# A change to a kernel

A Trainium2 kernel in raw Bass. Each change is traced through the code before it is run; then its result is given, and at the end why.

## The inputs

The reference program's inputs, by name, type and shape:

~~~text
x: float32 [4, 512, 256]
ctx_1024: float32 [4, 512, 256]
g_xattn: float32 [1]
g_ffn: float32 [1]
L0_xattn_Wq: float32 [256, 256]
L0_xattn_bq: float32 [256]
L0_xattn_Wk: float32 [256, 256]
L0_xattn_bk: float32 [256]
L0_xattn_Wv: float32 [256, 256]
L0_xattn_bv: float32 [256]
L0_xattn_Wo: float32 [256, 256]
L0_xattn_bo: float32 [256]
L0_ffn_w_router: float32 [256, 8]
L0_ffn_fc1_w: float32 [8, 256, 512]
L0_ffn_fc2_w: float32 [8, 256, 256]
L0_ffn_gate_w: float32 [256, 512]
L0_ffn_up_w: float32 [256, 512]
L0_ffn_down_w: float32 [512, 256]
~~~

## The kernel

This version passes the check below. Parts that the changes do not touch are left out, as marked.

~~~python
from contextlib import ExitStack
import concourse.bass as bass
from concourse import mybir
P = 128
ALU = mybir.AluOpType
ACT = mybir.ActivationFunctionType
AX = mybir.AxisListType
F32 = mybir.dt.float32
BF16 = mybir.dt.bfloat16
U32 = mybir.dt.uint32
I32 = mybir.dt.int32
def flamingo_layer(nc, x, ctxT, g_xattn, g_ffn, WqT, bq, WkT, bk, WvT, bv, WoT, bo,
                   w_router, fc1_w, fc2_w, gate_w, up_w, down_w, out):
    B, S, D = x.shape
    H = 16
    DK = D // H
    T = B * S
    NT = T // P
    TB = S // P
    DC = D // P
    E = fc1_w.shape[0]
    I2 = fc1_w.shape[2]
    IE = I2 // 2
    ISH = gate_w.shape[1]
    IC = ISH // P
    G = 4
# ... lines 27 to 29 left out
    Q_PART = [0, 1, 2, 0, 1, 0]
    K_PART = [0, 0, 0, 1, 1, 2]
    KS = TERMS * DK
    KM = KS + 2
# ... lines 34 to 48 stand in the diff
    token_y = nc.dram_tensor("token_y", (2 * T + SLOTS * P, D), F32, kind="Internal").ap()
    with ExitStack() as stack:
        def sb(name, shape, dt=F32):
            return stack.enter_context(nc.sbuf_tensor(name, shape, dt))
        def sem(name):
            return stack.enter_context(nc.semaphore(name))
        def sems(name, n):
            return [sem(f"{name}{i}") for i in range(n)]
        ident = sb("ident", [P, P])
        before = sb("before", [P, P])
        ones = sb("ones", [P, P])
        W = {n: sb(f"w_{n}", [P, DC, D]) for n in "qkvo"}
# ... lines 61 to 65 left out
        fc2 = sb("fc2", [P, IE // P, E, D])
# ... lines 67 to 74 left out
        X = sb("X", [P, NT, D])
        CH = sb("CH", [P, NT, DT])
        ZERO = sb("ZERO", [P, DT])
# ... lines 78 to 82 left out
        R1 = sb("R1", [P, 8192])
        R2 = sb("R2", [P, 8192])
        R3 = sb("R3", [P, 8192])
        R4 = sb("R4", [P, NT * VROW + 1024])
        PS = stack.enter_context(nc.psum_tensor("PS", [P, 8, 512], F32))
        fc1 = R3[:, :].rearrange("p (c e n) -> p c e n", c=DC, e=E)
        XN = R2[:, 0:2048].rearrange("p (s t d) -> p s t d", s=2, t=TB)
        XNT = R2[:, 2048:4096].rearrange("p (s c n) -> p s c n", s=2, c=DC)
        CT = R2[:, 4096:6144].rearrange("p (s c n) -> p s c n", s=2, c=DC)
# ... lines 92 to 96 left out
        PT = R2[:, :].rearrange("p (k h n) -> p k h n", k=TB, h=G)
        VA = R4[:, 0:NT * VROW].rearrange("p (t w) -> p t w", t=NT)
        OT = [R4[:, NT * VROW + 512 * i:NT * VROW + 512 * (i + 1)] for i in range(2)]
# ... lines 100 to 103 left out
        H2T = R1[:, 0:4096].rearrange("p (c n) -> p c n", c=DC)
        SG = R2[:, 4096:5120].rearrange("p (s n) -> p s n", s=2)
        HS = R1[:, 4096:8192].rearrange("p (s c n) -> p s c n", s=2, c=IC)
        XG = R4[:, 3072:3072 + UN * DT].rearrange("p (s d) -> p s d", s=UN)
        XGT = R4[:, 768:1536].rearrange("p (s d) -> p s d", s=UN)
        HE = R4[:, 1536:2304].rearrange("p (s d) -> p s d", s=UN)
# ... lines 110 to 115 stand in the diff
        ix8 = sb("ix8", [P, NT, 8], U32)
# ... lines 117 to 123 stand in the diff
        PRE = sb("PRE", [P, NT + 1, E])
        RK = sb("RK", [P, TB, E])
        PM = sb("PM", [P, NT, 2, E])
        posf = sb("posf", [P, NT, 2])
        pos = sb("pos", [P, NT, 2], U32)
        spill = sb("spill", [P, SLOTS])
        destf = sb("destf", [P, SLOTS])
# ... lines 131 to 149 stand in the diff
        qk_done, v_done = sem("qk_done"), sem("v_done")
        wq_scaled = sem("wq_scaled")
        q1_ready, q2_ready, q3_ready = (sem(n) for n in ("q1_ready", "q2_ready", "q3_ready"))
        rest_ready = sem("rest_ready")
        qp_out = sems("qp_out", 4)
        va_ready = sem("va_ready")
        bv_ready, bvo_done, bo_scaled = sem("bv_ready"), sem("bvo_done"), sem("bo_scaled")
        va_ones = sem("va_ones")
        ld_group = sems("ld_group", NG)
        kones = sem("kones")
        smax_done, max_ready = sem("smax_done"), sem("max_ready")
        mt_done, m1_ready, m2_ready = sem("mt_done"), sem("m1_ready"), sem("m2_ready")
        m_in = sems("m_in", 2)
        st_done, exp_done, pv_done, ot_ready = sem("st_done"), sem("exp_done"), sem("pv_done"), sem("ot_ready")
# ... lines 164 to 167 left out
        tg_bo_ready, x_biased = sem("tg_bo_ready"), sem("x_biased")
        h2_ready, h2_t, lg_done, lg_ready = (sem(n) for n in ("h2_ready", "h2_t", "lg_done", "lg_ready"))
        dve_route, chosen, ranked, placed = sem("dve_route"), sem("chosen"), sem("ranked"), sem("placed")
        counted, table_ready, gap_ready, exp_sc = sem("counted"), sem("table_ready"), sem("gap_ready"), sem("exp_sc")
        tokens_in, token_of, dest_ready, combined = (sem(n) for n in ("tokens_in", "token_of", "dest_ready", "combined"))
        zero_ready, zero_out, padded, scattered = sem("zero_ready"), sem("zero_out"), sem("padded"), sem("scattered")
        gu_done, silu_ready, hs_ready, down_done, base_ready = (sem(n) for n in ("gu_done", "silu_ready", "hs_ready", "down_done", "base_ready"))
        xg_in = sems("xg_in", UN)
        xg_t, xgt_ready, h1_done, se_ready, he_ready, he1 = (sem(n) for n in ("xg_t", "xgt_ready", "h1_done", "se_ready", "he_ready", "he1"))
        he_t, het_ready, y_done, y_ready = (sem(n) for n in ("he_t", "het_ready", "y_done", "y_ready"))
        y_out = sems("y_out", UN)
        ga_in = sems("ga_in", B)
        tile_ready, out_done = sem("tile_ready"), sem("out_done")
        block = stack.enter_context(nc.Block())
# ... lines 182 to 196 stand in the diff
        def smax_schedule(i, kt):
            s = 4 * i + 6 + kt
            return s if s < GROUPS * G else None
        OUT_AT = TB + 1
        M2_AT = 2 * TB + 2
        BE = B - 2
# ... lines 203 to 205 left out
        USERS = [("ctx_t", 0, 0), ("ctx_t", 0, 1), ("wo", 0, 0), ("wo", 0, 1), ("ctx_t", 1, 0), ("ctx_t", 1, 1),
                 ("wo", 1, 0), ("wo", 1, 1), ("h2_t", 0, 0), ("h2_t", 0, 1), ("ctx_t", 2, 0), ("ctx_t", 2, 1),
                 ("router", 0, 0), ("wo", 2, 0), ("wo", 2, 1), ("h2_t", 1, 0), ("h2_t", 1, 1), ("rank", 0, 0),
                 ("router", 1, 0), ("ctx_t", 3, 0), ("ctx_t", 3, 1), ("rank", 1, 0), ("wo", 3, 0), ("wo", 3, 1),
                 ("h2_t", 2, 0), ("h2_t", 2, 1), ("router", 2, 0), ("h2_t", 3, 0), ("h2_t", 3, 1),
                 ("rank", 2, 0), ("router", 3, 0), ("rank", 3, 0), ("count", 0, 0)]
# ... lines 212 to 217 stand in the diff
        def qk_bank(b, j):
            return 2 + j if b < B - 1 or j < 2 else j - 2
        def smax_bank(n):
# ... lines 221 to 233 left out
        def _(sp):
# ... lines 235 to 256 left out
            def load_group(i):
# ... lines 258 to 260 left out
                rows = slice(g * G * DK, (g + 1) * G * DK)
# ... lines 262 to 282 left out
            for i in range(GROUPS):
# ... lines 284 to 287 left out
                if i == 1:
                    for t_, src in ((wgate, gate_w), (wup, up_w), (wdown, down_w)):
                        sp.dma_start(t_[:, :, :], src.rearrange("(c p) n -> p c n", p=P)).then_inc(w_in["shared"], 16)
                    sp.wait_ge(wr_zero, 1)
                    sp.dma_start(wr[:, :, 0:E], w_router.rearrange("(c p) n -> p c n", p=P)).then_inc(w_in["router"], 16)
                if 2 <= i < 2 + E // 2:
                    e = slice(2 * (i - 2), 2 * (i - 1))
                    for c in range(DC):
                        sp.dma_start(fc1[:, c, e, :], fc1_w[e, c * P:(c + 1) * P, :].rearrange("e p n -> p e n"))\
                          .then_inc(w_in["fc1"], 16)
                    for c in range(IE // P):
                        sp.dma_start(fc2[:, c, e, :], fc2_w[e, c * P:(c + 1) * P, :].rearrange("e p n -> p e n"))\
                          .then_inc(w_in["fc2"], 16)
                if i == 2 + E // 2:
                    sp.wait_ge(zero_ready, 3)
                    sp.dma_start(slot_x[E * CAP:ROWS, :].rearrange("(n p) d -> p n d", p=P),
# ... lines 304 to 332 stand in the diff
                  .then_inc(ga_in[b], 16)
            for n in range(NT // 2):
                b, h = divmod(n, 2)
# ... lines 336 to 339 left out
                sp.dma_start(out[b, 2 * h * P:2 * (h + 1) * P, :].rearrange("(t p) d -> p t d", p=P),
                             X[:, 2 * n:2 * n + 2, :]).then_inc(out_done, 16)
            sp.wait_ge(out_done, 16 * (NT // 2))
        @block.gpsimd
        def _(pool):
            nc.gpsimd.memset(ident[:, :], 0.0).then_inc(const_ready, 1)
            nc.gpsimd.memset(before[:, :], 1.0).then_inc(const_ready, 1)
            nc.gpsimd.memset(ones[:, :], 1.0).then_inc(consts, 1)
            nc.gpsimd.memset(minus_half[:, :], -0.5).then_inc(consts, 1)
            nc.gpsimd.memset(ZERO[:, 0:D], 0.0).then_inc(zero_ready, 1)
            nc.gpsimd.memset(ZERO[:, D:D + 1], 16.0 * T).then_inc(zero_ready, 1)
            nc.gpsimd.memset(ZERO[:, D + 1:DT], -1.0).then_inc(zero_ready, 1)
            nc.gpsimd.iota(spill[:, :], [[P, SLOTS]], base=2 * T, channel_multiplier=1,
                           allow_small_or_imprecise_dtypes=True).then_inc(tokens_in, 1)
            nc.gpsimd.iota(CH[:, :, D], [[2 * P, NT]], base=0, channel_multiplier=2,
                           allow_small_or_imprecise_dtypes=True).then_inc(tokens_in, 1)
            pool.wait_ge(const_ready, 2)
            nc.gpsimd.affine_select(out=ident[:, :], in_=ident[:, :], compare_op=ALU.not_equal, fill=1.0, base=0,
                                    pattern=[[-1, P]], channel_multiplier=1).then_inc(consts, 1)
            nc.gpsimd.affine_select(out=before[:, :], in_=before[:, :], compare_op=ALU.is_gt, fill=0.0, base=0,
# ... lines 360 to 368 stand in the diff
            nc.gpsimd.memset(PRE[:, 0, :], 0.0).then_inc(consts, 1)
            nc.gpsimd.memset(wr[:, :, :], 0.0).then_inc(wr_zero, 1)
            nc.gpsimd.memset(VA[:, :, :], 1.0).then_inc(va_ones, 1)
            pool.wait_ge(consts, 2)
            pool.wait_ge(va_ones, 1)
            def rstd_first(b):
                pool.wait_ge(ln_ve, b + 1)
                sl = slice(b * TB, (b + 1) * TB)
                nc.gpsimd.tensor_tensor(rstd[:, sl], var_eps[:, sl], minus_half[:, sl], ALU.pow).then_inc(ln_rstd, 1)
            def third_part(b, j):
                pool.wait_ge(q2_ready, 4 * b + j + 1)
                nc.gpsimd.tensor_tensor(QP[:, j, 2, :], REST[:, j, :], QP[:, j, 1, :], ALU.subtract).then_inc(q3_ready, 1)
            rstd_first(0)
            rstd_first(1)
            assert NG == B
            for b in range(B):
# ... lines 385 to 394 left out
                if b == B - 1:
                    pool.wait_ge(scaled, 3)
                    nc.gpsimd.tensor_scalar(tg_bo[:, :], bo_row[:, :], tg[:, 0:1], None, ALU.mult).then_inc(bo_scaled, 1)
# ... lines 398 to 404 left out
            def scatter(b, tiles=(0, 1, 2, 3)):
                pool.wait_ge(tokens_in, 2)
                pool.wait_ge(placed, b + 1)
                for t in (b * TB + n for n in tiles):
# ... lines 409 to 414 stand in the diff
                nc.gpsimd.tensor_tensor(X[:, t, :], X[:, t, :], tg_bo[:, :], ALU.add).then_inc(x_biased, 1)
            for b in range(B - 1):
                rstd_second(b)
# ... lines 418 to 423 left out
            for j in range(SLOTS):
                pool.wait_ge(dest_ready, j + 1)
                pool.wait_ge(y_ready, j + 1)
                nc.gpsimd.indirect_dma_start(token_y, bass.IndirectOffsetOnAxis(ap=dest[:, j:j + 1], axis=0),
                                             YE[:, j % UN, :], None).then_inc(y_out[j % UN], 16)
        @block.scalar
        def _(act):
# ... lines 431 to 434 left out
            def v_copy(b, h):
                act.wait_ge(v_done, 2 * b + h + 1)
                at = slice(b * TB + 2 * h, b * TB + 2 * h + 2)
# ... lines 438 to 547 left out
            for b in range(1, BE):
                for c in range(IC):
# ... lines 550 to 552 left out
                    nc.scalar.activation(sc[:, 1, :], sc[:, 0, :], ACT.Exp).then_inc(exp_sc, 1)
            act.wait_ge(xg_t, 1)
            nc.scalar.copy(XGT[:, 0, :], PS[:, 0, 0:D]).then_inc(xgt_ready, 1)
# ... lines 556 to 573 stand in the diff
        @block.vector
        def _(dve):
            def layernorm(b, n0):
                sl = slice(b * TB, (b + 1) * TB)
                for t in range(TB):
                    nc.vector.bn_stats(stats[:, b * TB + t, :], X[:, b * TB + t, :]).then_inc(ln_stats, 1)
# ... lines 580 to 583 left out
                nc.vector.tensor_scalar(var_eps[:, sl], mv[:, sl, 1], EPS, None, ALU.add).then_inc(ln_ve, 1)
# ... lines 585 to 712 left out
            def step(ins):
                chain[0] += 1
                ins.then_inc(dve_route, 1)
                dve.wait_ge(dve_route, chain[0])
            def many(instructions):
                for ins in instructions:
                    chain[0] += 1
                    ins.then_inc(dve_route, 1)
                dve.wait_ge(dve_route, chain[0])
            def choose(b):
# ... lines 723 to 732 left out
                for t in tiles:
                    ins = nc.vector.tensor_tensor(PRE[:, t + 1, :], PRE[:, t, :], OHS[:, t, :], ALU.add)
# ... lines 735 to 737 left out
                    else:
                        step(ins)
            def place(b):
                sl = slice(b * TB, (b + 1) * TB)
                dve.wait_ge(ranked, b + 1)
                step(nc.vector.tensor_tensor(RK[:, :, :], PS[:, bank("rank", b), 0:TB * E].rearrange("p (t e) -> p t e", t=TB),
                                             ecap[:, :].unsqueeze(1).to_broadcast([P, TB, E]), ALU.add))
                step(nc.vector.tensor_tensor(PM[:, sl, :, :], OH[:, sl, :, :],
                                             RK[:, :, :].unsqueeze(2).to_broadcast([P, TB, 2, E]), ALU.mult))
                step(nc.vector.tensor_reduce(posf[:, sl, :], PM[:, sl, :, :], AX.X, ALU.add))
                nc.vector.tensor_copy(pos[:, sl, :], posf[:, sl, :]).then_inc(placed, 1)
                dve.wait_ge(placed, b + 1)
            def tabulate():
# ... lines 751 to 775 stand in the diff
                if n == 1:
                    residual(0)
                    statistics(0)
# ... lines 779 to 841 left out
            nc.vector.tensor_tensor(sc[:, 0, :], mx8[:, :, 1], mx8[:, :, 0], ALU.subtract).then_inc(gap_ready, 1)
            place(3)
            hidden(1, 1)
            tabulate()
            hidden(1, 2)
# ... lines 847 to 852 stand in the diff
            step(nc.vector.tensor_scalar(sc[:, 2, :], sc[:, 1, :], 1.0, None, ALU.add))
            step(nc.vector.reciprocal(sc[:, 3, :], sc[:, 2, :]))
            step(nc.vector.tensor_tensor(sc[:, 0, :], sc[:, 1, :], sc[:, 3, :], ALU.mult))
            step(nc.vector.tensor_scalar(scg[:, 0, :], sc[:, 3, :], tg[:, 1:2], None, ALU.mult))
            step(nc.vector.tensor_scalar(scg[:, 1, :], sc[:, 0, :], tg[:, 1:2], None, ALU.mult))
            def slot_result(it, u):
                dve.wait_ge(y_done, it * UN + u + 1)
                wait(dve, y_out[u], it * 16)
# ... lines 861 to 871 stand in the diff
                it, u = divmod(j, UN)
                dve.wait_ge(se_ready, j + 1)
                wait(dve, he_t, j - UN + 1)
# ... lines 875 to 886 stand in the diff
                nc.vector.scalar_tensor_tensor(out=X[:, t, :], in0=GA[:, t, 0, :], scalar=scg[:, 0, t:t + 1],
                                               in1=X[:, t, :], op0=ALU.mult, op1=ALU.add).then_inc(combined, 1)
                dve.wait_ge(combined, t + 1)
                nc.vector.scalar_tensor_tensor(out=X[:, t, :], in0=GA[:, t, 1, :], scalar=scg[:, 1, t:t + 1],
                                               in1=X[:, t, :], op0=ALU.mult, op1=ALU.add).then_inc(tile_ready, 1)
            tiles = iter(range(NT))
            def combine_next(count):
                for _ in range(count):
                    combine(next(tiles))
            for b, tiles_after in zip(range(BE, B), COMBINED):
                for c in range(IC):
                    hidden(b, c)
                    if c == 0 and b > BE:
# ... lines 900 to 906 left out
        def _(pe):
            mm = nc.tensor.matmul
# ... lines 909 to 912 left out
            def rows_transpose(b):
                for c in range(DC):
# ... lines 915 to 918 left out
                    for t in range(TB):
                        last = nc.tensor.transpose(PS[:, c, t * P:(t + 1) * P], XN[:, b % 2, t, c * P:(c + 1) * P], ident[:, :])
# ... lines 921 to 953 left out
            def value_rows(b, h):
# ... lines 955 to 962 left out
                for t in (2 * h, 2 * h + 1):
                    for c in range(DC):
                        last = mm(PS[:, v_bank(b, h), (t % 2) * D:(t % 2 + 1) * D], CT[:, b % 2, c, t * P:(t + 1) * P],
# ... lines 966 to 969 left out
            def chunk(b, j):
# ... lines 971 to 982 left out
                w, src = (W["k"], CT) if j < 2 else (W["q"], XNT)
                for c in range(DC):
                    last = mm(PS[:, qk_bank(b, j), :], w[:, c, (j % 2) * P:(j % 2 + 1) * P], src[:, b % 2, c, :],
# ... lines 986 to 1011 left out
            def values(i, kt):
# ... lines 1013 to 1019 left out
                for j in range(G):
                    last = mm(PS[32 * j:32 * j + VW, 6, :], VA[:, b * TB + kt, (g * G + j) * VS:(g * G + j) * VS + VW], PT[:, kt, j, :],
                              start=(kt == 0), stop=(kt == TB - 1), tile_position=(0, 32 * j))
                last.then_inc(pv_done, 1)
            def out_transpose(i):
# ... lines 1025 to 1027 left out
                for qt in range(TB):
                    last = nc.tensor.transpose(PS[:, 7, qt * P:(qt + 1) * P], OT[i % 2][:, qt * P:(qt + 1) * P], ident[:, :])
# ... lines 1030 to 1046 left out
            def ctx_transpose(b):
                pe.wait_ge(ctx_ready, NG * (b + 1))
                for c in range(DC):
                    bank_free("ctx_t", b, c)
                    for t in range(TB):
                        last = nc.tensor.transpose(PS[:, bank("ctx_t", b, c), t * P:(t + 1) * P],
                                                   CH[:, b * TB + t, c * P:(c + 1) * P], ident[:, :])
                    last.then_inc(ct_t, 1)
            def out_projection(b, halves=(0, 1)):
# ... lines 1056 to 1058 left out
                for h in halves:
                    bank_free("wo", b, h)
                    for t in range(2):
                        for c in range(DC):
                            last = mm(PS[:, bank("wo", b, h), t * D:(t + 1) * D],
# ... lines 1064 to 1066 left out
            def h2_transpose(b):
                pe.wait_ge(h2_ready, TB * (b + 1))
                for c in range(DC):
                    bank_free("h2_t", b, c)
                    for t in range(TB):
                        last = nc.tensor.transpose(PS[:, bank("h2_t", b, c), t * P:(t + 1) * P],
                                                   CH[:, b * TB + t, c * P:(c + 1) * P], ident[:, :])
                    last.then_inc(h2_t, 1)
            def router(b):
# ... lines 1076 to 1079 left out
                for t in range(TB):
                    for c in range(DC):
                        last = mm(PS[32 * t:32 * (t + 1), bank("router", b), 0:P], wr[:, c, :],
# ... lines 1083 to 1088 left out
            def rank(b):
                sl = slice(b * TB, (b + 1) * TB)
                at = PS[:, bank("rank", b), 0:TB * E]
# ... lines 1092 to 1095 left out
            def bias_product():
# ... lines 1097 to 1099 left out
                for c in range(DC):
                    last = mm(PS[:, 7, 0:D], bv_wide[:, c, :], W["o"][:, c, :], start=(c == 0), stop=(c == DC - 1))
# ... lines 1102 to 1159 left out
            def gate_up(b, c):
# ... lines 1161 to 1173 left out
                for k, w in enumerate((wgate, wup)):
                    for d in range(DC):
                        last = mm(PS[:, gu_bank(n, k), :], w[:, d, c * P:(c + 1) * P], H2T[:, d, b * S:(b + 1) * S],
                                  start=(d == 0), stop=(d == DC - 1))
                last.then_inc(gu_done, 1)
            def down(b):
                for c in range(IC):
                    pe.wait_ge(hs_ready, IC * b + c + 1)
                    if b == 0:
                        pe.wait_ge(ctx_ready, GROUPS)
                    for t in range(TB):
                        if b and c == 0:
                            pe.wait_ge(base_ready, 2 * (b - 1) + t // 2 + 1)
                        last = mm(PS[:, 6 + t // 2, (t % 2) * D:(t % 2 + 1) * D], HS[:, b % 2, c, t * P:(t + 1) * P],
                                  wdown[:, c, :], start=(c == 0 and t % 2 == 0), stop=(c == IC - 1), skip_group_check=True)
                        if t % 2 and c == IC - 1:
                            last.then_inc(down_done, 1)
            def count():
# ... lines 1192 to 1215 left out
            count()
            down(0)
            gate_up(1, 3)
            pe.wait_ge(w_in["fc1"], 16 * DC * E // 2)
            pe.wait_ge(w_in["fc2"], 16 * (IE // P) * E // 2)
            pe.wait_ge(table_ready, 3)
            expert1 = [pe.alloc_register(f"expert1_{u}") for u in range(UN)]
# ... lines 1223 to 1282 stand in the diff
                    if (b, c) != (BE, 0):
                        gate_up(b, c)
                if b == BE:
                    pe.wait_ge(y_ready, SLOTS)
                down(b)
_INS = ['x', 'ctx_1024T', 'g_xattn', 'g_ffn', 'WqT', 'bq', 'WkT', 'bk', 'WvT', 'bv', 'WoT', 'bo',
        'w_router', 'fc1_w', 'fc2_w', 'gate_w', 'up_w', 'down_w']
def kernel(**inputs):
# ... lines 1291 to 1294 left out
    B, S, D = a['x'].shape
# ... lines 1296 to 1314 left out
~~~

## The check

Each version is built for the chip and then run in the instruction-level simulator with its race detector on. The run must end, and the outputs must be finite and agree with the reference within bounds. A version can fail by a data race, a semaphore race, a deadlock, NaN or inf, wrong values, a read of memory that it has not written, or a refusal by the build. The simulator fills memory that was never written with NaN and refuses most reads of bytes that still belong to an earlier tile.

## Change 1, to the kernel above

~~~diff
--- before.py
+++ after.py
@@ -34,15 +34,22 @@
     VW = 2 * DK
     VS = DK + 1
     VROW = (H - 1) * VS + VW
-    SLOTS = (2 * T + E * (P - 1)) // P
+    UR = 32
+    UP = P // UR
+    WHOLE = -((E * (P - 1) - 2 * T) // P)
+    UNITS = (2 * T + E * (UR - 1)) // UR - UP * WHOLE
+    MIXED = -(-UNITS // UP)
+    SLOTS = WHOLE + MIXED
     UN = 3
-    assert SLOTS % UN == 0
-    PASSES = SLOTS // UN
+    FIRST_MIXED = 2 * UN
+    MIXED_AT = [FIRST_MIXED + UN * m for m in range(MIXED)]
+    WHOLE_AT = [j for j in range(SLOTS) if j not in MIXED_AT]
+    assert MIXED_AT[-1] + UN <= SLOTS
     EPS = 1e-5
     q_scr = nc.dram_tensor("q_parts", (B, 3, D, S), BF16, kind="Internal").ap()
     k_scr = nc.dram_tensor("k_parts", (B, 3, D, S), BF16, kind="Internal").ap()
     CAP = T + P
-    SPARE = SLOTS - 2 * T // P
+    SPARE = -(-(UP * SLOTS - 2 * T // UR) // UP)
     ROWS = E * CAP + SPARE * P
     DT = D + 2
     slot_x = nc.dram_tensor("slot_x", (ROWS, DT), F32, kind="Internal").ap()
@@ -110,6 +117,8 @@
         HET = R4[:, 2304:3072].rearrange("p (s d) -> p s d", s=UN)
         SE = R2[:, 5120:5888].rearrange("p (s d) -> p s d", s=UN)
         YE = R2[:, 5888:6656].rearrange("p (s d) -> p s d", s=UN)
+        FU1 = R2[:, 0:4096].rearrange("p (g c n) -> p g c n", g=UP, c=DC)
+        FU2 = R1[:, 4096:6144].rearrange("p (g c n) -> p g c n", g=UP, c=IE // P)
         GA = R3[:, :].rearrange("p (t k d) -> p t k d", t=NT, k=2)
         LG = sb("LG", [P, NT, E])
         mx8 = sb("mx8", [P, NT, 8])
@@ -117,7 +126,10 @@
         ixf = sb("ixf", [P, NT, 2])
         io8 = sb("io8", [P, E])
         io16 = sb("io16", [P, NT])
-        io40 = sb("io40", [P, SLOTS])
+        io40 = sb("io40", [P, WHOLE])
+        unit_at = sb("unit_at", [P, MIXED])
+        unit_io = sb("unit_io", [1, 2, UP * MIXED])
+        io4 = sb("io4", [P, UP])
         ecap = sb("ecap", [P, E])
         OH = sb("OH", [P, NT, 2, E])
         OHS = sb("OHS", [P, NT, E])
@@ -131,19 +143,29 @@
         dest = sb("dest", [P, SLOTS], U32)
         cnt_gt = sb("cnt_gt", [P, E, NT])
         tl = sb("tl", [P, 4, E])
-        hop = sb("hop", [1, E])
-        ge = sb("ge", [P, 2, SLOTS, E])
+        rest_of = sb("rest_of", [P, E])
+        rest_gt = sb("rest_gt", [P, E, UP])
+        un = sb("un", [P, 4, E])
+        capped = sb("capped", [P, E])
+        taken = sb("taken", [P, E + 1])
+        hop = sb("hop", [1, 3, E])
+        ge = sb("ge", [P, 2, UP * MIXED, E])
+        gem = sb("gem", [P, MIXED, E])
         eidf = sb("eidf", [P, SLOTS])
-        rowf = sb("rowf", [1, SLOTS])
-        eid = sb("eid", [1, SLOTS], I32)
-        row = sb("row", [1, SLOTS], I32)
+        rowf = sb("rowf", [1, UP * MIXED])
+        ueidf = sb("ueidf", [1, UP * MIXED])
+        eid = sb("eid", [1, WHOLE], I32)
+        row = sb("row", [1, WHOLE], I32)
+        unit_eid = sb("unit_eid", [1, UP * MIXED], I32)
+        unit_row = sb("unit_row", [1, UP * MIXED], I32)
         pad = sb("pad", [1, E], I32)
         sc = sb("sc", [P, 4, NT])
         scg = sb("scg", [P, 2, NT])
         w_in = {n: sem(f"w_in_{n}") for n in ("q", "k", "v", "o", "router", "shared", "fc1", "fc2", "bias", "small")}
         x_in = sems("x_in", B)
         ct_in = sems("ct_in", 2)
-        const_ready, consts = sem("const_ready"), sem("consts")
+        const_ready, consts, units_io = sem("const_ready"), sem("consts"), sem("units_io")
+        fu1_dve, fu1_act, fu2_dve, fu2_act = (sem(n) for n in ("fu1_dve", "fu1_act", "fu2_dve", "fu2_act"))
         scaled = sem("scaled")
         ln_stats, ln_mv, ln_ve, ln_rstd = sem("ln_stats"), sem("ln_mv"), sem("ln_ve"), sem("ln_rstd")
         xn_ready, xt_done, xnt_ready = sem("xn_ready"), sem("xt_done"), sem("xnt_ready")
@@ -182,15 +204,14 @@
         def wait(eng, s, n):
             if not isinstance(n, int) or n > 0:
                 eng.wait_ge(s, n)
-        def over_slots(eng, step):
-            for it in range(2):
-                for u in range(UN):
-                    step(it, u, it == 0, False)
-            with eng.Fori(2, PASSES - 1) as it:
-                for u in range(UN):
-                    step(it, u, False, False)
-            for u in range(UN):
-                step(PASSES - 1, u, False, True)
+        def mixed(j):
+            return j in MIXED_AT
+        def rows_in(j):
+            return sum(16 * UP if mixed(i) else 16 for i in range(j % UN, j + 1, UN))
+        def table_column(j):
+            return WHOLE + MIXED_AT.index(j) if mixed(j) else WHOLE_AT.index(j)
+        def units(m):
+            return range(UP * m, UP * (m + 1))
         EARLY = 6 * G
         EARLY_V = ((0, 0, 0, 0), (0, 0, 0, 0), (0, 0, 0, 0), (1, 1, 1, 1))
         EARLY_J = ((0, 0, 0, 0), (0, 0, 0, 0), (2, 2, 2, 2), (2, 2, 3, 3))
@@ -212,6 +233,8 @@
         def bank(kind, b, part=0):
             return 3 + USERS.index((kind, b, part)) % 3
         def gu_bank(n, k):
+            if n >= IC * BE:
+                return n % 2 + 2 * k
             if n % 2 == 0:
                 return k
             return (2, 6)[k] if n < IC else 2 + k
@@ -304,29 +327,43 @@
                                  ZERO[:, :].unsqueeze(1).to_broadcast([P, SPARE, DT])).then_inc(zero_out, 16)
             pad_row = [sp.alloc_register(f"pad_row_{e}") for e in range(E)]
             load_row = [sp.alloc_register(f"load_row_{u}") for u in range(UN)]
-            def rows_at(register, last):
-                return bass.ds(sp.snap(register, min_val=0, max_val=last), P)
+            unit_rows = [sp.alloc_register(f"unit_rows_{g}") for g in range(UP)]
+            def rows_at(register, count, last):
+                return bass.ds(sp.snap(register, min_val=0, max_val=last - count), count)
             sp.wait_ge(table_ready, 3)
             for e in range(E):
                 sp.reg_load(pad_row[e], pad[0:1, e:e + 1])
-                sp.dma_start(slot_x[rows_at(pad_row[e], E * CAP - P), :], ZERO[:, :]).then_inc(padded, 16)
+                sp.dma_start(slot_x[rows_at(pad_row[e], UR, E * CAP), :], ZERO[0:UR, :]).then_inc(padded, 16)
             for u in range(UN):
                 sp.reg_load(load_row[u], row[0:1, u:u + 1])
             sp.wait_ge(zero_out, 16)
             sp.wait_ge(padded, 16 * E)
             sp.wait_ge(scattered, 16 * 2 * NT)
+            def load_whole(j):
+                u = j % UN
+                sp.dma_start(XG[:, u, :], slot_x[rows_at(load_row[u], P, ROWS), :]).then_inc(xg_in[u], 16)
+            def load_units(j):
+                u = j % UN
+                for g in range(UP):
+                    sp.dma_start(XG[UR * g:UR * (g + 1), u, :], slot_x[rows_at(unit_rows[g], UR, ROWS), :]).then_inc(xg_in[u], 16)
+            for j in range(UN):
+                load_whole(j)
+            for j in range(UN, SLOTS):
+                if mixed(j):
+                    sp.wait_ge(table_ready, 5)
+                    for g, w in enumerate(units(MIXED_AT.index(j))):
+                        sp.reg_load(unit_rows[g], unit_row[0:1, w:w + 1])
+                else:
+                    w = table_column(j)
+                    sp.reg_load(load_row[j % UN], row[0:1, w:w + 1])
+                sp.wait_ge(xg_t, j - UN + 1)
+                sp.wait_ge(dest_ready, j - UN + 1)
+                if mixed(j):
+                    load_units(j)
+                else:
+                    load_whole(j)
             for u in range(UN):
-                sp.dma_start(XG[:, u, :], slot_x[rows_at(load_row[u], ROWS - P), :]).then_inc(xg_in[u], 16)
-            def slot_dmas(it, u, first, last):
-                j = it * UN + u
-                if not last:
-                    sp.reg_load(load_row[u], row[0:1, bass.ds(j + UN, 1)])
-                    sp.wait_ge(xg_t, j + 1)
-                    sp.wait_ge(dest_ready, j + 1)
-                    sp.dma_start(XG[:, u, :], slot_x[rows_at(load_row[u], ROWS - P), :]).then_inc(xg_in[u], 16)
-            over_slots(sp, slot_dmas)
-            for u in range(UN):
-                sp.wait_ge(y_out[u], 16 * (SLOTS // UN))
+                sp.wait_ge(y_out[u], 16 * len(range(u, SLOTS, UN)))
             for b in range(B):
                 sp.dma_start(GA[:, b * TB:(b + 1) * TB, :, :].rearrange("p t k d -> p t (k d)"),
                              token_y[2 * b * S:2 * (b + 1) * S, :].rearrange("(t p k) d -> p t (k d)", p=P, k=2))\
@@ -360,9 +397,9 @@
                                     pattern=[[1, P]], channel_multiplier=-1).then_inc(consts, 1)
             nc.gpsimd.iota(io8[:, :], [[1, E]], base=0, channel_multiplier=0,
                            allow_small_or_imprecise_dtypes=True).then_inc(consts, 1)
-            nc.gpsimd.iota(io16[:, :], [[P, NT]], base=0, channel_multiplier=0,
+            nc.gpsimd.iota(io16[:, :], [[P, NT]], base=P, channel_multiplier=0,
                            allow_small_or_imprecise_dtypes=True).then_inc(consts, 1)
-            nc.gpsimd.iota(io40[:, :], [[1, SLOTS]], base=0, channel_multiplier=0,
+            nc.gpsimd.iota(io40[:, :], [[1, WHOLE]], base=0, channel_multiplier=0,
                            allow_small_or_imprecise_dtypes=True).then_inc(consts, 1)
             nc.gpsimd.iota(ecap[:, :], [[CAP, E]], base=0, channel_multiplier=0,
                            allow_small_or_imprecise_dtypes=True).then_inc(consts, 1)
@@ -409,6 +446,19 @@
                     for k in range(2):
                         nc.gpsimd.indirect_dma_start(slot_x, bass.IndirectOffsetOnAxis(ap=pos[:, t, k:k + 1], axis=0),
                                                      CH[:, t, :], None).then_inc(scattered, 16)
+            nc.gpsimd.memset(taken[:, E:E + 1], 0.0).then_inc(units_io, 1)
+            nc.gpsimd.iota(io4[:, :], [[UR, UP]], base=0, channel_multiplier=0,
+                           allow_small_or_imprecise_dtypes=True).then_inc(units_io, 1)
+            for g in range(UP):
+                pool.wait_ge(units_io, 2 + g)
+                nc.gpsimd.iota(unit_at[UR * g:UR * (g + 1), :], [[UP, MIXED]], base=g, channel_multiplier=0,
+                               allow_small_or_imprecise_dtypes=True).then_inc(units_io, 1)
+            pool.wait_ge(units_io, 2 + UP)
+            nc.gpsimd.iota(unit_io[:, 0, :], [[1, UP * MIXED]], base=0, channel_multiplier=0,
+                           allow_small_or_imprecise_dtypes=True).then_inc(units_io, 1)
+            nc.gpsimd.iota(unit_io[:, 1, :], [[UR, UP * MIXED]], base=0, channel_multiplier=0,
+                           allow_small_or_imprecise_dtypes=True).then_inc(units_io, 1)
+            pool.wait_ge(units_io, 4 + UP)
             pool.wait_ge(xn_ready, NT)
             pool.wait_ge(tg_bo_ready, 1)
             for t in range(NT):
@@ -556,18 +606,39 @@
             def hidden_copy(j, u):
                 act.wait_ge(he_t, j + 1)
                 nc.scalar.copy(HET[:, u, :], PS[:, 4, 0:IE]).then_inc(het_ready, 1)
-            def slot_acts(it, u, first, last):
-                j = it * UN + u
+            fu_act = [act.alloc_register(f"fu_act_{g}") for g in (2, 3)]
+            def unit_expert(register):
+                return bass.ds(act.snap(register, min_val=0, max_val=E - 1), 1)
+            def unit_first(m, c):
+                act.wait_ge(h1_done, MIXED_AT[m] - UN + 1)
+                if c == 0:
+                    act.wait_ge(table_ready, 5)
+                    for r, w in zip(fu_act, units(m)[2:]):
+                        act.reg_load(r, unit_eid[0:1, w:w + 1])
+                for r, g in zip(fu_act, (2, 3)):
+                    nc.scalar.copy(FU1[:, g, c:c + 1, :], fc1[:, c, unit_expert(r), :]).then_inc(fu1_act, 1)
+            def unit_second(m):
+                act.wait_ge(y_done, MIXED_AT[m] - UN + 1)
+                for r, g in zip(fu_act, (2, 3)):
+                    for c in range(IE // P):
+                        nc.scalar.copy(FU2[:, g, c:c + 1, :], fc2[:, c, unit_expert(r), :]).then_inc(fu2_act, 1)
+            for j in range(SLOTS):
+                u = j % UN
                 act.wait_ge(h1_done, j + 1)
                 wait(act, he_ready, j - UN + 1)
                 nc.scalar.activation(SE[:, u, :], PS[:, 1 + u, 0:IE], ACT.Silu).then_inc(se_ready, 1)
-                if not (last and u == UN - 1):
+                if j + 1 < SLOTS:
                     act.wait_ge(xg_t, j + 2)
                     nc.scalar.copy(XGT[:, (u + 1) % UN, :], PS[:, 0, 0:D]).then_inc(xgt_ready, 1)
-                if not (first and u == 0):
-                    hidden_copy(j - 1, (u - 1) % UN)
-            over_slots(act, slot_acts)
-            hidden_copy(SLOTS - 1, UN - 1)
+                if j:
+                    hidden_copy(j - 1, (j - 1) % UN)
+                m, at = divmod(j - (FIRST_MIXED - UN), UN)
+                if 0 <= m < MIXED:
+                    if at < DC:
+                        unit_first(m, at)
+                    else:
+                        unit_second(m)
+            hidden_copy(SLOTS - 1, (SLOTS - 1) % UN)
             for b in range(BE, B):
                 for c in range(IC):
                     silu(b, c)
@@ -751,25 +822,55 @@
                 dve.wait_ge(counted, 1)
                 total = PS[:, bank("count", 0), 0:E]
                 step(nc.vector.tensor_tensor(cnt_gt[:, :, :], total.unsqueeze(2).to_broadcast([P, E, NT]),
-                                             io16[:, :].unsqueeze(1).to_broadcast([P, E, NT]), ALU.is_gt))
+                                             io16[:, :].unsqueeze(1).to_broadcast([P, E, NT]), ALU.is_ge))
                 nc.vector.tensor_tensor(pad[:, :], PS[0:1, bank("count", 0), 0:E], ecap[0:1, :], ALU.add).then_inc(table_ready, 1)
                 step(nc.vector.tensor_reduce(tl[:, 0, :], cnt_gt[:, :, :], AX.X, ALU.add))
-                src = 0
+                many([nc.vector.scalar_tensor_tensor(out=rest_of[:, :], in0=tl[:, 0, :], scalar=-float(P), in1=total,
+                                                     op0=ALU.mult, op1=ALU.add),
+                      nc.vector.tensor_scalar(hop[:, 0, :], tl[0:1, 0, :], -float(P), float(CAP), ALU.mult, ALU.add)])
+                summed(tl)
+                step(nc.vector.tensor_tensor(ge[:, 0, 0:WHOLE, :], io40[:, :].unsqueeze(2).to_broadcast([P, WHOLE, E]),
+                                             tl[:, 3, :].unsqueeze(1).to_broadcast([P, WHOLE, E]), ALU.is_ge))
+                many([nc.vector.tensor_tensor(ge[0:1, 1, 0:WHOLE, :], ge[0:1, 0, 0:WHOLE, :],
+                                              hop[:, 0, :].unsqueeze(1).to_broadcast([1, WHOLE, E]), ALU.mult),
+                      nc.vector.tensor_reduce(eidf[:, 0:WHOLE], ge[:, 0, 0:WHOLE, :], AX.X, ALU.add)])
+                step(nc.vector.tensor_reduce(rowf[:, 0:WHOLE], ge[0:1, 1, 0:WHOLE, :], AX.X, ALU.add))
+                nc.vector.scalar_tensor_tensor(out=row[:, :], in0=io40[0:1, :], scalar=float(P), in1=rowf[:, 0:WHOLE],
+                                               op0=ALU.mult, op1=ALU.add).then_inc(table_ready, 1)
+                nc.vector.tensor_scalar(eid[:, :], eidf[0:1, 0:WHOLE], float(E - 1), None, ALU.min).then_inc(table_ready, 1)
+            def summed(rows):
                 for n, d in enumerate((1, 2, 4)):
-                    to = n + 1
-                    many([nc.vector.tensor_copy(tl[:, to, 0:d], tl[:, src, 0:d]),
-                          nc.vector.tensor_tensor(tl[:, to, d:E], tl[:, src, d:E], tl[:, src, 0:E - d], ALU.add)])
-                    src = to
-                many([nc.vector.tensor_scalar(hop[:, :], tl[0:1, 0, :], -float(P), float(CAP), ALU.mult, ALU.add),
-                      nc.vector.tensor_tensor(ge[:, 0, :, :], io40[:, :].unsqueeze(2).to_broadcast([P, SLOTS, E]),
-                                              tl[:, 3, :].unsqueeze(1).to_broadcast([P, SLOTS, E]), ALU.is_ge)])
-                many([nc.vector.tensor_tensor(ge[0:1, 1, :, :], ge[0:1, 0, :, :],
-                                              hop[:, :].unsqueeze(1).to_broadcast([1, SLOTS, E]), ALU.mult),
-                      nc.vector.tensor_reduce(eidf[:, :], ge[:, 0, :, :], AX.X, ALU.add)])
+                    many([nc.vector.tensor_copy(rows[:, n + 1, 0:d], rows[:, n, 0:d]),
+                          nc.vector.tensor_tensor(rows[:, n + 1, d:E], rows[:, n, d:E], rows[:, n, 0:E - d], ALU.add)])
+            def tabulate_units():
+                dve.wait_ge(units_io, 4 + UP)
+                dve.wait_ge(table_ready, 3)
+                many([nc.vector.tensor_tensor(rest_gt[:, :, :], rest_of[:, :].unsqueeze(2).to_broadcast([P, E, UP]),
+                                              io4[:, :].unsqueeze(1).to_broadcast([P, E, UP]), ALU.is_gt),
+                      nc.vector.tensor_scalar(capped[:, :], tl[:, 3, :], float(WHOLE), float(P), ALU.min, ALU.mult)])
+                many([nc.vector.tensor_reduce(un[:, 1, :], rest_gt[:, :, :], AX.X, ALU.add),
+                      nc.vector.tensor_copy(taken[:, 0:1], capped[:, 0:1]),
+                      nc.vector.tensor_tensor(taken[:, 1:E], capped[:, 1:E], capped[:, 0:E - 1], ALU.subtract)])
+                step(nc.vector.scalar_tensor_tensor(out=un[:, 2, :], in0=tl[:, 0, :], scalar=float(UP), in1=un[:, 1, :],
+                                                    op0=ALU.mult, op1=ALU.add))
+                step(nc.vector.scalar_tensor_tensor(out=un[:, 0, :], in0=taken[:, 0:E], scalar=-1.0 / UR, in1=un[:, 2, :],
+                                                    op0=ALU.mult, op1=ALU.add))
+                many([nc.vector.tensor_scalar(hop[:, 1, :], un[0:1, 0, :], -float(UR), float(CAP), ALU.mult, ALU.add),
+                      nc.vector.tensor_tensor(hop[:, 2, :], taken[0:1, 1:E + 1], taken[0:1, 0:E], ALU.subtract)])
+                step(nc.vector.tensor_tensor(hop[:, 0, :], hop[:, 1, :], hop[:, 2, :], ALU.add))
+                summed(un)
+                many([nc.vector.tensor_tensor(gem[:, :, :], unit_at[:, :].unsqueeze(2).to_broadcast([P, MIXED, E]),
+                                              un[:, 3, :].unsqueeze(1).to_broadcast([P, MIXED, E]), ALU.is_ge),
+                      nc.vector.tensor_tensor(ge[0:1, 0, :, :], unit_io[:, 0, :].unsqueeze(2).to_broadcast([1, UP * MIXED, E]),
+                                              un[0:1, 3, :].unsqueeze(1).to_broadcast([1, UP * MIXED, E]), ALU.is_ge)])
+                many([nc.vector.tensor_reduce(eidf[:, WHOLE:SLOTS], gem[:, :, :], AX.X, ALU.add),
+                      nc.vector.tensor_reduce(ueidf[:, :], ge[0:1, 0, :, :], AX.X, ALU.add),
+                      nc.vector.tensor_tensor(ge[0:1, 1, :, :], ge[0:1, 0, :, :],
+                                              hop[:, 0, :].unsqueeze(1).to_broadcast([1, UP * MIXED, E]), ALU.mult)])
                 step(nc.vector.tensor_reduce(rowf[:, :], ge[0:1, 1, :, :], AX.X, ALU.add))
-                nc.vector.scalar_tensor_tensor(out=row[:, :], in0=io40[0:1, :], scalar=float(P), in1=rowf[:, :],
-                                               op0=ALU.mult, op1=ALU.add).then_inc(table_ready, 1)
-                nc.vector.tensor_scalar(eid[:, :], eidf[0:1, :], float(E - 1), None, ALU.min).then_inc(table_ready, 1)
+                nc.vector.scalar_tensor_tensor(out=unit_row[:, :], in0=rowf[:, :], scalar=taken[0:1, 0:1],
+                                               in1=unit_io[:, 1, :], op0=ALU.add, op1=ALU.add).then_inc(table_ready, 1)
+                nc.vector.tensor_scalar(unit_eid[:, :], ueidf[:, :], float(E - 1), None, ALU.min).then_inc(table_ready, 1)
             def tail(n):
                 if n == 0:
                     ctt_second(0)
@@ -847,6 +948,7 @@
             for h in range(2):
                 shared_out(0, h)
             hidden(1, 3)
+            tabulate_units()
             for h in range(2):
                 shared_out(1, h)
             dve.wait_ge(exp_sc, 1)
@@ -861,11 +963,27 @@
                 nc.vector.tensor_copy(YE[:, u, :], PS[:, 5 + u, 0:D]).then_inc(y_ready, 1)
             def destination(j):
                 u = j % UN
-                dve.wait_ge(xg_in[u], 16 * (j // UN + 1))
-                nc.vector.scalar_tensor_tensor(out=destf[:, j:j + 1], in0=XG[:, u, D + 1:DT], scalar=eidf[:, j:j + 1],
+                dve.wait_ge(xg_in[u], rows_in(j))
+                nc.vector.scalar_tensor_tensor(out=destf[:, j:j + 1], in0=XG[:, u, D + 1:DT], scalar=eidf[:, table_column(j):table_column(j) + 1],
                                                in1=XG[:, u, D:D + 1], op0=ALU.not_equal, op1=ALU.add).then_inc(token_of, 1)
                 dve.wait_ge(token_of, j + 1)
                 nc.vector.tensor_tensor(dest[:, j:j + 1], destf[:, j:j + 1], spill[:, j:j + 1], ALU.min).then_inc(dest_ready, 1)
+            fu_dve = [dve.alloc_register(f"fu_dve_{g}") for g in (0, 1)]
+            def unit_expert(register):
+                return bass.ds(dve.snap(register, min_val=0, max_val=E - 1), 1)
+            def unit_first(m, c):
+                dve.wait_ge(h1_done, MIXED_AT[m] - UN + 1)
+                if c == 0:
+                    dve.wait_ge(table_ready, 5)
+                    for r, w in zip(fu_dve, units(m)[0:2]):
+                        dve.reg_load(r, unit_eid[0:1, w:w + 1])
+                for r, g in zip(fu_dve, (0, 1)):
+                    nc.vector.tensor_copy(FU1[:, g, c:c + 1, :], fc1[:, c, unit_expert(r), :]).then_inc(fu1_dve, 1)
+            def unit_second(m):
+                dve.wait_ge(y_done, MIXED_AT[m] - UN + 1)
+                for r, g in zip(fu_dve, (0, 1)):
+                    for c in range(IE // P):
+                        nc.vector.tensor_copy(FU2[:, g, c:c + 1, :], fc2[:, c, unit_expert(r), :]).then_inc(fu2_dve, 1)
             dve.wait_ge(tokens_in, 2)
             destination(0)
             for j in range(SLOTS):
@@ -875,12 +993,16 @@
                 nc.vector.tensor_tensor(HE[:, u, :], SE[:, u, :], PS[:, 1 + u, IE:I2], ALU.mult).then_inc(he_ready, 1)
                 if j + 1 < SLOTS:
                     destination(j + 1)
-                if u == UN - 1:
-                    slot_result(it, 0)
-                elif it:
-                    slot_result(it - 1, u + 1)
-            for u in (1, 2):
-                slot_result(PASSES - 1, u)
+                if j >= 2:
+                    slot_result(*divmod(j - 2, UN))
+                m, at = divmod(j - (FIRST_MIXED - UN), UN)
+                if 0 <= m < MIXED:
+                    if at < DC:
+                        unit_first(m, at)
+                    else:
+                        unit_second(m)
+            for j in (SLOTS - 2, SLOTS - 1):
+                slot_result(*divmod(j, UN))
             def combine(t):
                 dve.wait_ge(ga_in[t // TB], 16)
                 dve.wait_ge(base_ready, 2 * min(t // TB + 1, B - 1))
@@ -1223,60 +1345,84 @@
             expert2 = [pe.alloc_register(f"expert2_{u}") for u in range(UN)]
             def expert_of(register):
                 return bass.ds(pe.snap(register, min_val=0, max_val=E - 1), 1)
-            def transpose_rows(it, u):
-                pe.wait_ge(xg_in[u], (it + 1) * 16)
-                wait(pe, xgt_ready, it * UN + u)
+            def load_expert(register, j):
+                if not mixed(j):
+                    w = table_column(j)
+                    pe.reg_load(register, eid[0:1, w:w + 1])
+            def transpose_rows(j):
+                u = j % UN
+                pe.wait_ge(xg_in[u], rows_in(j))
+                wait(pe, xgt_ready, j)
                 for c in range(DC):
                     last = nc.tensor.transpose(PS[:, 0, c * P:(c + 1) * P], XG[:, u, c * P:(c + 1) * P], ident[:, :])
                 last.then_inc(xg_t, 1)
-            def transpose_hidden(j, u):
+            def transpose_hidden(j):
+                u = j % UN
                 pe.wait_ge(he_ready, j + 1)
                 wait(pe, het_ready, j)
                 for c in range(IE // P):
                     last = nc.tensor.transpose(PS[:, 4, c * P:(c + 1) * P], HE[:, u, c * P:(c + 1) * P], ident[:, :])
                 last.then_inc(he_t, 1)
-            def second_product(j, u):
-                e = expert_of(expert2[u])
+            def first_product(j):
+                u = j % UN
+                pe.wait_ge(xgt_ready, j + 1)
+                wait(pe, he_ready, j - UN + 1)
+                if mixed(j):
+                    m = MIXED_AT.index(j)
+                    pe.wait_ge(fu1_dve, 2 * DC * (m + 1))
+                    pe.wait_ge(fu1_act, 2 * DC * (m + 1))
+                    for c in range(DC):
+                        for g in range(UP):
+                            last = mm(PS[UR * g:UR * (g + 1), 1 + u, :], XGT[:, u, c * P + UR * g:c * P + UR * (g + 1)],
+                                      FU1[:, g, c, :], start=(c == 0), stop=(c == DC - 1), tile_position=(0, UR * g))
+                else:
+                    e = expert_of(expert1[u])
+                    for c in range(DC):
+                        last = mm(PS[:, 1 + u, :], XGT[:, u, c * P:(c + 1) * P], fc1[:, c, e, :],
+                                  start=(c == 0), stop=(c == DC - 1))
+                last.then_inc(h1_done, 1)
+            def second_product(j):
+                u = j % UN
                 pe.wait_ge(het_ready, j + 1)
                 wait(pe, y_ready, j - UN + 1)
-                for c in range(IE // P):
-                    last = mm(PS[:, 5 + u, 0:D], HET[:, u, c * P:(c + 1) * P], fc2[:, c, e, :],
-                              start=(c == 0), stop=(c == IE // P - 1))
+                if mixed(j):
+                    m = MIXED_AT.index(j)
+                    pe.wait_ge(fu2_dve, 2 * (IE // P) * (m + 1))
+                    pe.wait_ge(fu2_act, 2 * (IE // P) * (m + 1))
+                    for c in range(IE // P):
+                        for g in range(UP):
+                            last = mm(PS[UR * g:UR * (g + 1), 5 + u, 0:D], HET[:, u, c * P + UR * g:c * P + UR * (g + 1)],
+                                      FU2[:, g, c, :], start=(c == 0), stop=(c == IE // P - 1), tile_position=(0, UR * g))
+                else:
+                    e = expert_of(expert2[u])
+                    for c in range(IE // P):
+                        last = mm(PS[:, 5 + u, 0:D], HET[:, u, c * P:(c + 1) * P], fc2[:, c, e, :],
+                                  start=(c == 0), stop=(c == IE // P - 1))
                 last.then_inc(y_done, 1)
-            def slot_matmuls(it, u, first, last):
-                j = it * UN + u
-                e = expert_of(expert1[u])
-                pe.wait_ge(xgt_ready, j + 1)
-                wait(pe, he_ready, j - UN + 1)
-                for c in range(DC):
-                    last_mm = mm(PS[:, 1 + u, :], XGT[:, u, c * P:(c + 1) * P], fc1[:, c, e, :],
-                                 start=(c == 0), stop=(c == DC - 1))
-                last_mm.then_inc(h1_done, 1)
-                if not (last and u == UN - 1):
-                    pe.reg_load(expert1[(u + 1) % UN], eid[0:1, bass.ds(j + 1, 1)])
-                if not (first and u == 0):
-                    pe.reg_load(expert2[(u - 1) % UN], eid[0:1, bass.ds(j - 1, 1)])
-                if u < UN - 1:
-                    transpose_rows(it, u + 1)
-                elif not last:
-                    transpose_rows(it + 1, 0)
-                if not (first and u == 0):
-                    transpose_hidden(j - 1, (u - 1) % UN)
-                if first and u == UN - 1:
+            load_expert(expert1[0], 0)
+            down(BE - 1)
+            transpose_rows(0)
+            for j in range(SLOTS):
+                first_product(j)
+                if j + 1 < SLOTS:
+                    load_expert(expert1[(j + 1) % UN], j + 1)
+                if j:
+                    load_expert(expert2[(j - 1) % UN], j - 1)
+                if j + 1 < SLOTS:
+                    transpose_rows(j + 1)
+                if j:
+                    transpose_hidden(j - 1)
+                if j == UN - 1:
                     pe.wait_ge(base_ready, 2 * BE)
-                if not (first and u < 2):
-                    second_product(j - 2, (u - 2) % UN)
-            pe.reg_load(expert1[0], eid[0:1, 0:1])
-            down(BE - 1)
-            transpose_rows(0, 0)
-            over_slots(pe, slot_matmuls)
+                if j >= 2:
+                    second_product(j - 2)
             pe.wait_ge(xgt_ready, SLOTS)
-            pe.wait_ge(he_ready, SLOTS - UN + 1)
+            pe.wait_ge(he_ready, SLOTS - 1)
             gate_up(BE, 0)
-            transpose_hidden(SLOTS - 1, UN - 1)
-            second_product(SLOTS - 2, (SLOTS - 2) % UN)
-            pe.reg_load(expert2[UN - 1], eid[0:1, SLOTS - 1:SLOTS])
-            second_product(SLOTS - 1, UN - 1)
+            transpose_hidden(SLOTS - 1)
+            second_product(SLOTS - 2)
+            load_expert(expert2[(SLOTS - 1) % UN], SLOTS - 1)
+            second_product(SLOTS - 1)
             pe.wait_ge(he_ready, SLOTS)
             for b in range(BE, B):
                 for c in range(IC):
~~~

### Trace

1. Inventory, in diff order.
- Constants: UR, UP, WHOLE, UNITS, MIXED, SLOTS, MIXED_AT, WHOLE_AT, SPARE.
- Views: FU1 on R2[0:4096], FU2 on R1[4096:6144].
- Tables: io40 shrinks; unit_at, unit_io, io4, rest_of, rest_gt, un, capped, taken, gem, ueidf, unit_eid and unit_row are new; hop and ge change shape.
- Semaphores: units_io, fu1_dve, fu1_act, fu2_dve, fu2_act.
- `over_slots` is replaced by unrolled loops; `gu_bank` changes for n >= 8.
- SP: 32-row pads, whole loads, four-part loads into XG.
- Pool: io16 base P, new iotas.
- ACT and DVE: copies into FU1 and FU2; DVE also gets `tabulate_units`.
- PE: column-tiled products for mixed slots, banks 1+u and 5+u.

2. Sizes. USERS and the layouts give B=4, TB=4, T=2048, NT=16, D=256, DC=2, E=8, IE=256, IC=4. WHOLE = -((1016-4096)//128) = 25. UNITS = 4344//32 - 100 = 35, MIXED = 9, SLOTS = 34. MIXED_AT = 6, 9, ..., 30, and 30+3 <= 34. The remaining slots number 25. Is WHOLE always available? Full blocks total at least 3080/128 = 24.06, hence 25. Every whole slot is full of scattered rows.

3. Whole table. io16 holds 128, 256, ..., 2048 and `ALU.is_ge` counts floor(c/128). hop is CAP - 128*floor, so row = 128*j + the hops of finished experts, correct. `rest_of` reads the count bank (5) after `pad` has raised table_ready to 1. Can PE overwrite it? The printed PE work goes to banks 6 and 7 (`down(0)`) and 2 and 3 (`gate_up(1, 3)`), then waits table_ready 3, which follows the `many` that waited for rest_of. Closed.

4. Unit table. un[1] = ceil(rest/32); un[2] adds 4*floor; un[0] subtracts taken/32. The hop is -32*un[0] + CAP + taken[e+1] - taken[e]. For expert k the last terms telescope to taken[k]-taken[0], and `scalar=taken[0:1, 0:1]` restores taken[0]. Row = k*CAP + taken[k] + 32*(w-prefix). After all experts, taken[8]=0 gives E*CAP + 32*(w-total). The smallest unit total, whole blocks included, is 128 against 136 places, so 8 spare units are 256 rows: SPARE = 2. `last - count` holds the final start.

5. Is every row read by a unit written? Units reach ceil(c/32)*32, and 32 pad rows begin at c. Their end, at most e*CAP+2080, stays below (e+1)*CAP = e*CAP+2176. Spare rows come from the `zero_out` DMA. SP waits for padded, zero_out and scattered before any load. No unwritten row is met.

6. DVE hazards in `tabulate_units`. It waits table_ready 3, so the old readers of rowf have finished; `many` and `step` separate each write from its reader. un[1] is overwritten by `summed(un)` only after un[2] has read it. taken[:, E:E+1] comes from Pool: units_io gets 2 + 4 + 2 = 8 and DVE waits 4+UP = 8. table_ready 4 and 5 are issued only after the wait for 3 has passed. SP, ACT and DVE wait for 5 before their register loads. Integers and the factor 1/32 are exact in fp32. Two SBUF inputs always start at partition 0, as the Trainium skill's VectorE page asks.

7. Destination. unit_at holds 4*m+g on partitions 32g to 32g+31, so each quarter obtains its own expert in eidf column 25+m, matching `table_column`. A pad row has expert -1 and token 16T+1, so `min` selects spill. token_y has SLOTS*P spill rows and all are distinct.

8. XG counts. All mixed slots have u=0: slot 0 needs 16, slot 3 32, slot 6 96, slot 30 608, slot 33 624. Four DMAs share xg_in[0]; the DMA page warns about partial counts, but both readers wait for the full sum. The reload waits xg_t and dest_ready for slot j-3. y_out totals are 12, 11 and 11 scatters, as `len(range(u, SLOTS, UN))` says.

9. FU1. unit_first for m=0 runs at j=3 and j=4, for m=8 at 27 and 28. Each engine increments 2 per c, 4 per m, matching `2 * DC * (m + 1)`. Is the old copy still being read? h1_done >= MIXED_AT[m]-2 includes the preceding mixed slot. fc1 arrival was awaited by PE before h1_done began. R2[0:4096] excludes SG, SE and YE; earlier PT reads precede h1_done on PE. The views at lines 92-96 and 100-103 are left out, so a further live tenant cannot be checked.

10. FU2. unit_second runs at j=5, ..., 29 and waits for y_done of slot MIXED_AT[m]-3, the prior user. FU2 shares bytes with HS[:, 0]: `down(0)` is earlier on PE. `hidden(2, c)` overwrites after gate_up(2, 0), which PE issues after second_product(30); the skill's TensorE page gives in-order matmul completion. Closed.

11. Cycle test at j=5. DVE waits y_done 4. PE first needs XG slot 6, whose load needs xg_t 4 and dest_ready 4, both already given; transpose_hidden(4) needs he_ready 5; second_product(3) needs het_ready 4, from ACT at j=4. ACT's own unit_second comes after hidden_copy(4). first_product(6) needs only copies from j=3 and j=4. A middle slot repeats this with UN spacing; at m=8 second_product(30), on PE at j=32, needs copies from j=29. No cycle.

12. Mixed matmuls. XGT columns c*128+32g land in output partitions 32g with tile_position (0, 32g). The PSUM page makes start clear bits per bank and quadrant, so interleaving the four groups with c outside is independent. PV already uses that tile shape. rhs is [128, 512] and output one bank; the second product uses 256 columns.

13. Tail. Slot 33 owns bank 1, slot 31 bank 2, slot 32 bank 3. PE waits xgt_ready 34 and he_ready 33 before gate_up(2, 0), now banks 0 and 2. Both are free, and bank 1 is avoided. n=9 takes 1 and 3 after he_ready 34. expert2 registers for 31, 32 and 33 are loaded before use, and `load_expert` skips only mixed slots. gate_up's own waits (1161-1173) are left out, but parity of n still separates consecutive bank pairs.

14. Build. Table growth is roughly 1 KiB per partition; the full total cannot be formed. Unrolling multiplies `snap` calls (69 on SP); whether registers are recycled is not stated by the Trainium skill.

15. Weighing. No fault follows from the printed lines. The riskiest new access is FU2 over HS[:, 0], closed by gate_up(2, 0) following second_product(30) on PE, together with y_done waits. Residual doubt is unseen tenants of R2 and register pressure. The forecast is a pass.

Verdict before the run: it passes the check (chance of passing: 80 in 100).

### Result

The version passed the check. It also gave the right result on a Trainium2 chip.

## Why change 1 passed

A near version failed with a data race:

~~~text
RaceCondition: Serialization hazard (Pool instruction with Q7 core 2 writing SBUF partitions 32-47 then Pool instruction with Q7 core 0 writing SBUF partitions 32-47): the earlier instruction is Pool instruction #23 and engine Pool is only synchronized with Pool instructions through #6 when the current instruction issues; two Q7 cores both reading, or both writing, the same 16 SBUF partitions at the same time can corrupt data and hang the Pool engine (seen on trn2 hardware). Make the Pool engine wait for the earlier instruction's completion before it issues the current one.
Earlier instruction:
[cut]
~~~

From that version to this one (the hunks that bear on the fault; one other is left out):

~~~diff
--- before.py
+++ after.py
@@ -405,14 +405,4 @@
                            allow_small_or_imprecise_dtypes=True).then_inc(consts, 1)
             nc.gpsimd.memset(PRE[:, 0, :], 0.0).then_inc(consts, 1)
-            nc.gpsimd.memset(taken[:, E:E + 1], 0.0).then_inc(units_io, 1)
-            nc.gpsimd.iota(io4[:, :], [[UR, UP]], base=0, channel_multiplier=0,
-                           allow_small_or_imprecise_dtypes=True).then_inc(units_io, 1)
-            for g in range(UP):
-                nc.gpsimd.iota(unit_at[UR * g:UR * (g + 1), :], [[UP, MIXED]], base=g, channel_multiplier=0,
-                               allow_small_or_imprecise_dtypes=True).then_inc(units_io, 1)
-            nc.gpsimd.iota(unit_io[:, 0, :], [[1, UP * MIXED]], base=0, channel_multiplier=0,
-                           allow_small_or_imprecise_dtypes=True).then_inc(units_io, 1)
-            nc.gpsimd.iota(unit_io[:, 1, :], [[UR, UP * MIXED]], base=0, channel_multiplier=0,
-                           allow_small_or_imprecise_dtypes=True).then_inc(units_io, 1)
             nc.gpsimd.memset(wr[:, :, :], 0.0).then_inc(wr_zero, 1)
             nc.gpsimd.memset(VA[:, :, :], 1.0).then_inc(va_ones, 1)
~~~

The easiest place to break was Pool's fill of `unit_at[UR * g:UR * (g + 1), :]`. Those four iotas start at partitions 0, 32, 64 and 96. Q7 cores are counted from the operand's start partition, so the g = 1 iota has core 0 on partitions 32-47, where a start-0 instruction over all 128 partitions has core 2.

The near version issued `taken`, `io4` and the four iotas with no wait. Its message names core 2, then core 0, both writing partitions 32-47, with Pool synchronized only through #6 while the earlier instruction is #23. The pair is likely `io4`, or another start-0 fill, then the g = 1 iota. Different tensors do not help: the message's rule concerns the partitions.

Here `pool.wait_ge(units_io, 2 + g)` makes g = 0 wait for 2 (`taken` and `io4` complete) and g = 1 wait for 3, so the start-0 fills are finished. On the far side, `pool.wait_ge(units_io, 2 + UP)` waits for 6 before `unit_io`, and `pool.wait_ge(units_io, 4 + UP)` for 8 before the start-0 additions into X. That protects the way back to the ordinary core map. The same lines were also moved later; a run with only the move or only the waits is not run.

The rule comes from the message; the GPSIMD page adds that consecutive Pool instructions are no barrier between cores.

The trace in hindsight. The outcome was right, but the deciding risk was missed. Step 6 recounts units_io as 2 + 4 + 2 = 8 for DVE and never asks why Pool itself waits between its iotas. Steps 3, 4, 8, 10, 11 and 13 close real risks of the new table, loads and banks.

Step 7, "token 16T+1": the pad row stores `16.0 * T`; 16T+1 is destf after `not_equal` adds 1. Step 11, "first_product(6) needs only copies from j=3 and j=4": it also waits for xgt_ready 7 and he_ready 4. ACT raises xgt_ready to 7 at j = 5 before its `unit_second`, so no cycle follows.

Step 9 left R2's unseen tenants open and step 14 left register pressure open; the build and the clean run settle both for this version.

To carry over. When Pool compute instructions with a non-zero start partition are added beside start-0 ones, map the Q7 cores of each from its own start partition, and check that Pool waits for completion wherever two different cores meet on the same 16 partitions, before and after the group.
